# A change to a kernel

A Trainium2 kernel in Tile. Each change is traced through the code before it is run; then its result is given, and at the end why.

## The inputs

The reference program's inputs, by name, type and shape:

~~~text
x: float32 [8, 256, 128]
ctx_512: float32 [8, 1601, 64]
L0_xattn_Wq: float32 [128, 128]
L0_xattn_bq: float32 [128]
L0_xattn_Wk: float32 [64, 128]
L0_xattn_bk: float32 [128]
L0_xattn_Wv: float32 [64, 128]
L0_xattn_bv: float32 [128]
L0_xattn_Wo: float32 [128, 128]
L0_xattn_bo: float32 [128]
L0_ffn_gamma1: float32 [128]
L0_ffn_Wq: float32 [128, 128]
L0_ffn_bq: float32 [128]
L0_ffn_Wdown: float32 [128, 64]
L0_ffn_bdown: float32 [64]
L0_ffn_Wup: float32 [64, 256]
L0_ffn_bup: float32 [256]
L0_ffn_Wo: float32 [128, 128]
L0_ffn_bo: float32 [128]
L0_ffn_gamma2: float32 [128]
L0_ffn_Wg: float32 [128, 8]
L0_ffn_bg: float32 [8]
L0_ffn_We: float32 [8, 128, 128]
L1_xattn_Wq: float32 [128, 1024]
L1_xattn_Wk: float32 [64, 1024]
L1_xattn_Wv: float32 [64, 1024]
L1_xattn_Wo: float32 [1024, 128]
L1_xattn_bo: float32 [128]
L1_ffn_w1: float32 [512, 128]
L1_ffn_conv_w: float32 [512, 1, 3]
L1_ffn_conv_b: float32 [512]
L1_ffn_w2: float32 [128, 512]
L2_xattn_Wq: float32 [128, 128]
L2_xattn_bq: float32 [128]
L2_xattn_Wk: float32 [64, 128]
L2_xattn_bk: float32 [128]
L2_xattn_Wv: float32 [64, 128]
L2_xattn_bv: float32 [128]
L2_ffn_macro_w: float32 [128, 4]
L2_ffn_micro_w: float32 [4, 128, 2]
L2_ffn_gate_w: float32 [8, 128, 256]
L2_ffn_up_w: float32 [8, 128, 256]
L2_ffn_down_w: float32 [8, 256, 128]
L3_xattn_Wq: float32 [128, 128]
L3_xattn_Wkv: float32 [256, 64]
L3_xattn_Wo: float32 [128, 128]
L3_ffn_gate_w: float32 [32, 128]
L3_ffn_gate_bias: float32 [32]
L3_ffn_w_gate: float32 [32, 64, 128]
L3_ffn_w_up: float32 [32, 64, 128]
L3_ffn_w_down: float32 [32, 128, 64]
L3_ffn_sh_gate: float32 [128, 128]
L3_ffn_sh_up: float32 [128, 128]
L3_ffn_sh_down: float32 [128, 128]
~~~

## The kernel

This version passes the check below. Parts that the changes do not touch are left out, as marked.

~~~python
from contextlib import ExitStack, contextmanager
import concourse.bass as bass
import concourse.tile as tile
from concourse import mybir
from concourse.masks import make_identity
from concourse._compat import with_exitstack
F32 = mybir.dt.float32
F32R = mybir.dt.float32r
AF = mybir.ActivationFunctionType
ALU = mybir.AluOpType
AX = mybir.AxisListType
P = 128
D = 128
DC = 64
NB = 8
LQ = 256
QT = LQ // P
LK = 1601
NC = (LK + P - 1) // P
LAST = LK - (NC - 1) * P
MAGIC = 12582912.0
TAKEN = -3.0e38
KW = LK + 1
RING = 4
@with_exitstack
def decoder_kernel(ctx: ExitStack, tc: tile.TileContext, a: dict, out: bass.AP):
    nc = tc.nc
    PS = bass.MemoryType.PSUM
    const = ctx.enter_context(tc.tile_pool(name="const", bufs=1))
# ... lines 30 to 36 left out
    def psum(**bufs):
        with ExitStack() as es:
            for n, k in bufs.items():
                ps[n] = es.enter_context(tc.tile_pool(name=f"ps_{n}", bufs=k, space=PS))
            yield
            ps.clear()
    def pm():
        return ps["m"].tile([P, 512], F32, tag="m", name="pm")
    def po():
        return ps["o"].tile([P, 512], F32, tag="o", name="o")
# ... lines 47 to 66 left out
    ident = const.tile([P, P], F32, name="ident")
# ... lines 68 to 96 left out
    X = []
# ... lines 98 to 102 left out
    wait.append(True)
# ... lines 104 to 130 left out
    b1o = rows("L1_xattn_bo", D)
    w1r = load("L1_ffn_w1", [P, 4, D], a["L1_ffn_w1"].rearrange("(c p) d -> p c d", p=P))
    cw = load("L1_ffn_conv_w", [P, 4, 3], a["L1_ffn_conv_w"].rearrange("(c p) o k -> p c (o k)", p=P))
    cb = const.tile([P, 4, 1], F32, name="conv_b")
    dma(out=cb, in_=a["L1_ffn_conv_b"].rearrange("(c p o) -> p c o", p=P, o=1))
    w2r = load("L1_ffn_w2", [P, 4, P], a["L1_ffn_w2"].rearrange("d (c p) -> d c p", p=P))
# ... lines 137 to 142 left out
    b2v = rows("L2_xattn_bv", D)
# ... lines 144 to 162 left out
    def flip(dst, src):
        m, n = src.shape
        pt = pm()
        nc.tensor.transpose(pt[0:n, 0:m], src, ident[0:m, 0:m])
        nc.scalar.copy(dst, pt[0:n, 0:m])
    def flip_tokens(pool, src, name, gamma=None):
        pt = pm()
        for j in range(QT):
            nc.tensor.transpose(pt[:, j * P:(j + 1) * P], src[:, j, :], ident)
        t = pool.tile([P, LQ], F32, tag=name, name=name)
        if gamma is None:
            nc.vector.tensor_copy(t, pt[:, 0:LQ])
        else:
            nc.vector.tensor_scalar(t, pt[:, 0:LQ], gamma, None, ALU.mult)
        return t
    def layernorm(pool, b):
        st = pool.tile([P, QT, 6], F32, tag="ln_st", name="ln_st")
        mv = pool.tile([P, QT, 2], F32, tag="ln_mv", name="ln_mv")
        rs = pool.tile([P, QT], F32, tag="ln_rs", name="ln_rs")
        y = pool.tile([P, QT, D], F32, tag="ln_y", name="ln_y")
        for j in range(QT):
            nc.vector.bn_stats(st[:, j, :], X[b][:, j, :])
        for j in range(QT):
            nc.vector.bn_aggr(mv[:, j, :], st[:, j, :])
        nc.scalar.activation(rs, mv[:, :, 1], AF.Sqrt, bias=eps_ln, scale=1.0)
        nc.vector.reciprocal(rs, rs)
        for j in range(QT):
            nc.vector.tensor_scalar(y[:, j, :], X[b][:, j, :], mv[:, j, 0:1], rs[:, j:j + 1],
                                    ALU.subtract, ALU.mult)
        return y
    def layernorm_all(pool, bs=range(NB)):
        n = len(bs)
        st = pool.tile([P, n, QT, 6], F32, name=f"la_st{n}")
        mv = pool.tile([P, n, QT, 2], F32, name=f"la_mv{n}")
        rs = pool.tile([P, n, QT], F32, name=f"la_rs{n}")
        for i, b in enumerate(bs):
            for j in range(QT):
                nc.vector.bn_stats(st[:, i, j, :], X[b][:, j, :])
        for i in range(n):
            for j in range(QT):
                nc.vector.bn_aggr(mv[:, i, j, :], st[:, i, j, :])
        nc.scalar.activation(rs, mv[:, :, :, 1], AF.Sqrt, bias=eps_ln, scale=1.0)
        nc.vector.reciprocal(rs, rs)
        return mv[:, :, :, 0], rs
    def normalise(pool, b, mean, rs):
        y = pool.tile([P, QT, D], F32, tag="ln_y", name="ln_y")
        for j in range(QT):
            nc.vector.tensor_scalar(y[:, j, :], X[b][:, j, :], mean[:, j:j + 1], rs[:, j:j + 1],
                                    ALU.subtract, ALU.mult)
        return y
    def normalise_of(pool, b, stats):
        return normalise(pool, b, stats[0][:, b, :], stats[1][:, b, :])
    I32 = mybir.dt.int32
    def guess(pool, x, name):
        r = pool.tile([P, x.shape[-1]], F32, tag=name, name=name)
        i = r.bitcast(I32)
        nc.vector.tensor_scalar(i, x.bitcast(I32), 1, None, ALU.logical_shift_right)
        nc.vector.tensor_scalar(i, i, -1, 0x5f3759df, ALU.mult, ALU.add)
        return r
    def refine(pool, r, x, name, eng=nc.gpsimd):
        t = pool.tile([P, x.shape[-1]], F32, tag=name, name=name)
        for _ in range(3):
            eng.tensor_tensor(t, r, r, ALU.mult)
            eng.tensor_tensor(t, t, x, ALU.mult)
            eng.tensor_scalar(t, t, -0.5, 1.5, ALU.mult, ALU.add)
            eng.tensor_tensor(r, r, t, ALU.mult)
    def moments(pool, b):
        st = pool.tile([P, QT, 6], F32, tag="mo_st", name="mo_st")
        mv = pool.tile([P, QT, 2], F32, tag="mo_mv", name="mo_mv")
        var = pool.tile([P, QT], F32, tag="mo_var", name="mo_var")
        for j in range(QT):
            nc.vector.bn_stats(st[:, j, :], X[b][:, j, :])
        for j in range(QT):
            nc.vector.bn_aggr(mv[:, j, :], st[:, j, :])
        nc.vector.tensor_scalar(var, mv[:, :, 1], 1e-5, None, ALU.add)
        return mv[:, :, 0], var
    def deviation(pool, b):
        mean, var = moments(pool, b)
# ... lines 241 to 253 stand in the diff
            es.enter_context(psum(s=4, t=2, o=1, m=1))
            es.enter_context(tc.manual_schedule())
            A = one.tile([P, n_heads, 2, DC], F32, name="A")
            B = one.tile([P, n_heads, D], F32, name="B")
            ct, v, y, yT, q, own = {}, {}, {}, {}, {}, {}
            def load_batch(b):
                ct[b] = two.tile([P, KW], F32R, tag="ct", name="ct")
                nc.sync.dma_start(out=ct[b].bitcast(F32), in_=ctd[b])
                v[b] = two.tile([P, NC, DC], F32, tag="v", name="v")
                load_context(v[b], b)
            load_batch(0)
# ... lines 265 to 293 stand in the diff
                yT[b] = flip_tokens(two, y[b], "yT")
            def query(b, h):
                pt = pm()
                nc.tensor.matmul(pt[:, 0:LQ], lhsT=A[:, h, :, :].rearrange("p s c -> p (s c)"), rhs=yT[b],
                                 start=True, stop=True)
                hi, lo = q[b, h] = [two.tile([P, LQ], F32R, tag=n, name=n) for n in ("qh", "ql")]
                src = pt[:, 0:LQ]
                if bias is None:
                    return (lambda: nc.scalar.copy(hi, src),
                            lambda: nc.vector.tensor_tensor(lo, src, hi.bitcast(F32), ALU.subtract))
                qb, kb, kb0 = bias
                for j in range(QT):
                    nc.tensor.matmul(pt[:, LQ + j:LQ + j + 1], lhsT=yT[b][:, j * P:(j + 1) * P], rhs=kb,
                                     start=True, stop=True)
                def low():
                    nc.vector.scalar_tensor_tensor(lo, src, qb, hi.bitcast(F32), ALU.add, ALU.subtract)
                    own[b] = two.tile([P, QT], F32, tag="own", name="own")
                    nc.vector.tensor_scalar(own[b], pt[:, LQ:LQ + QT], kb0, None, ALU.add)
                return lambda: nc.scalar.activation(hi, src, AF.Identity, bias=qb, scale=1.0), low
            jobs = [(b, h, j) for b in range(NB) for h in range(n_heads) for j in range(QT)]
            per_b = n_heads * QT
            st, e, ls, tail = {}, {}, {}, {}
            BANK = [(at, min(512, LK - at)) for at in range(0, LK, 512)]
            def scores(n, c):
                b, h, j = jobs[n]
                st[n, c] = ps["s"].tile([P, 512], F32, tag="s", name="st")
                at, w = 512 * c, min(512, KW - 512 * c)
                for i in range(2):
                    nc.tensor.matmul(st[n, c][:, 0:w], lhsT=q[b, h][i][:, j * P:(j + 1) * P],
                                     rhs=ct[b][:, at:at + w], start=(i == 0), stop=(i == 1))
            def maximum(n, c):
                if c == 0:
                    ls[n] = two.tile([P, 12], F32, tag="ls", name="ls", bufs=3)
                nc.vector.tensor_reduce(ls[n][:, c:c + 1], st[n, c][:, 0:BANK[c][1]], AX.X, ALU.max)
# ... lines 328 to 341 left out
            def turn(n, i):
                t = ps["t"].tile([P, 512], F32, tag="t", name="t")
                p = turned[n, i] = two.tile([P, 512], F32, tag="pt", name="pt", bufs=5)
                cs = range(4 * i, min(4 * i + 4, NC))
                m = P if cs[-1] < NC - 1 else LAST
                for c in cs:
                    nc.tensor.transpose(t[0:m, (c - 4 * i) * P:(c - 4 * i + 1) * P], e[n][:, c * P:c * P + m], ident)
                w = P * len(cs)
                (nc.scalar.copy if i < 2 else nc.vector.tensor_copy)(p[0:m, 0:w], t[0:m, 0:w])
            o = {}
            def values(n, cs):
                b, h, j = jobs[n]
                if cs[0] == 0:
                    o[n] = po()
                for c in cs:
                    m = P if c < NC - 1 else LAST
                    half = slice(DC * (c % 2), DC * (c % 2) + DC)
                    nc.tensor.matmul(o[n][half, 0:P], lhsT=v[b][0:m, c, :],
                                     rhs=turned[n, c // 4][0:m, (c % 4) * P:(c % 4 + 1) * P],
                                     start=(c < 2), stop=(c >= NC - 2))
            def sums(n):
                nc.vector.tensor_reduce(ls[n][:, 9:10], ls[n][:, 5:9], AX.X, ALU.add)
                nc.vector.reciprocal(ls[n][:, 9:10], ls[n][:, 9:10])
            def take(n):
                tail[n] = two.tile([P, P], F32, tag="os", name="os")
                nc.scalar.copy(tail[n], o[n][:, 0:P])
# ... lines 368 to 370 left out
            def add(n):
                b, h, j = jobs[n]
                nc.vector.scalar_tensor_tensor(X[b][:, j, :], o[n][:, P:P + D], ls[n][:, 9:10], X[b][:, j, :],
                                               ALU.mult, ALU.add)
            last = len(jobs) - 1
            loads, measures, starts, beside = {}, {}, {}, {}
            for b in range(NB):
# ... lines 378 to 388 stand in the diff
                        load_batch(b)
                    for b in measures.get(n, []):
                        measure(b)
                    for b in starts.get(n, []):
                        start_batch(b)
                        turn_y(b)
            for f in (*query(0, 0), *query(*jobs[2][0:2])):
# ... lines 396 to 400 left out
            for n, (b, h, j) in enumerate(jobs):
                more = n < last
                for k in loads.get(n, []):
                    load_batch(k)
                if more:
# ... lines 406 to 408 left out
                turn(n, 0)
                turn(n, 1)
# ... lines 411 to 413 left out
                for k in measures.get(n, []):
                    measure(k)
                for k in starts.get(n, []):
                    start_batch(k)
                    turn_y(k)
                if j == 1 and n + 3 <= last:
                    for f in query(*jobs[n + 3][0:2]):
                        f()
                if more:
                    exponentials(n + 1)
# ... lines 424 to 439 stand in the diff
        hb = mask.shape[1]
        mk = two.tile([P, hb, DC], F32, tag="mk", name="mk")
        nc.vector.tensor_tensor(mk, wkT[:, None, :].to_broadcast([P, hb, DC]),
                                mask[:, :, None].to_broadcast([P, hb, DC]), ALU.mult)
        pt = pm()
        pv = pt[:, 0:hb * DC].rearrange("p (h c) -> p h c", c=DC)
        nc.tensor.matmul(pt[:, 0:hb * DC], lhsT=wqT, rhs=mk.rearrange("p h c -> p (h c)"), start=True, stop=True)
        for s in range(2):
            nc.vector.tensor_scalar(A[:, h0:h0 + hb, s, :], pv, scale, None, ALU.mult)
        mv = two.tile([P, hb, 2, DC], F32, tag="mv", name="mv")
# ... lines 450 to 452 left out
        pt = po()
# ... lines 454 to 457 left out
    def maps1(one, two, A, B):
        def part(k):
            qk1, ov1 = big["1"]
            wqT = two.tile([P, P], F32, tag="wqT", name="wqT")
            wkT = two.tile([P, DC], F32, tag="wkT", name="wkT")
            wvT = two.tile([P, DC], F32, tag="wvT", name="wvT")
            pt = ps["t"].tile([P, 512], F32, tag="t", name="t")
            nc.tensor.transpose(pt[:, 0:P], qk1[:, k, :], ident)
            nc.tensor.transpose(pt[:, P:P + DC], qk1[0:DC, 8 + k, :], ident[0:DC, 0:DC])
            nc.tensor.transpose(pt[:, P + DC:2 * P], ov1[0:DC, 8 + k, :], ident[0:DC, 0:DC])
            nc.scalar.copy(wqT, pt[:, 0:P])
            nc.scalar.copy(wkT, pt[:, P:P + DC])
            nc.scalar.copy(wvT, pt[:, P + DC:2 * P])
            fold(two, A, B, 2 * k, wqT, wkT, wvT, ov1[:, k, :], heads2, 64 ** -0.5)
        return [lambda k=k: part(k) for k in range(8)]
    def maps2(one, two, A, B):
        def whole():
            wqT, wkT = (two.tile([P, P], F32, tag=n, name=n) for n in ("wqT", "wkT"))
# ... lines 476 to 491 left out
    def narrow(wq, wkT, wvT, wo, bq, bk, bv, bo, first):
        scale = 8 ** -0.5
        with ExitStack() as es:
            one = es.enter_context(tc.tile_pool(name="na1", bufs=1))
            two = es.enter_context(tc.tile_pool(name="na2", bufs=2))
# ... lines 497 to 505 left out
            y, yT, ct, raw, khl, qhl, od, sums, rs, ot, stats = ({} for _ in range(11))
# ... lines 507 to 535 left out
            def make_ct(b, ahead=False):
                nat = {}
                def cut(at, w):
# ... lines 539 to 541 left out
                    dst, src = n[0:m, 0:c1 - c0, :, :], raw[b][0:m, c0:c1, :]
# ... lines 543 to 548 left out
                def turn(at, w):
                    pt = bank()
                    c0 = at // P
                    for c in range(c0, -(-(at + w) // P)):
                        m = P if c < NC - 1 else LAST
                        nc.tensor.transpose(pt[:, c * P - at:c * P - at + m],
                                            nat[at][0:m, c - c0, :, :].rearrange("p s d -> p (s d)").bitcast(F32),
                                            ident[0:m, 0:m])
                    nc.scalar.copy(ct[b][:, at:at + w], pt[:, 0:w])
                    if at + w == LK:
                        nc.scalar.copy(ct[b][:, LK:KW], pt[:, w - 1:w])
                        nc.sync.dma_start(out=ctd[b], in_=ct[b].bitcast(F32))
# ... lines 561 to 583 left out
            def make_y(b, ahead=False):
                mean, rstd = stats[b]
# ... lines 586 to 592 left out
            def turn_y(b):
                pt = bank()
                for j in range(QT):
                    nc.tensor.transpose(pt[:, j * P:(j + 1) * P], y[b][:, j, :], ident)
                yT[b] = one.tile([P, LQ], F32, name="yT")
                nc.scalar.copy(yT[b], pt[:, 0:LQ])
# ... lines 599 to 624 left out
            def place(n, t, spread=False):
                b, i = divmod(n, 4)
                src = slice(32 * i + 16 * t, 32 * i + 16 * t + 16)
# ... lines 628 to 666 left out
            def finish(b):
                def invert(x):
                    if x == 0:
                        rs[b] = one.tile([P, LQ], F32, name="rs")
                        ot[b] = one.tile([P, LQ], F32, name="ot")
                    at = slice(x * P, (x + 1) * P)
# ... lines 673 to 732 left out
            before = []
            steps = (NC + 1) // 2
            more = maxima(1)
            for n in range(units):
# ... lines 737 to 745 left out
                done = 0
                beside = []
# ... lines 748 to 786 left out
                def values(c, e, cell=cell, i=i, v=v, b=b):
# ... lines 788 to 790 left out
                    for g in range(4):
                        h = 4 * i + g
                        at = 2 * D * c + 32 * (h // 2) + 2 * (h % 2)
                        nc.tensor.matmul(cell["o"][32 * g:32 * g + 32, :], lhsT=v[0:m, at:at + 32],
                                         rhs=e[0:m, g, c % 2, :], start=(c == 0), stop=(c == NC - 1))
                    if c == NC - 1:
                        os = two.tile([P, LQ], F32, tag="os", name="os")
                        nc.scalar.copy(os, cell["o"])
                        at = slice(32 * i, 32 * i + 32)
                        nc.sync.dma_start(out=od[b][at, :], in_=os[0:P:4, :])
                        nc.sync.dma_start(out=sums[b][at, :], in_=os[1:P:4, :])
                for p in range(steps):
                    e = two.tile([P, 4, 2, LQ], F32, tag="e", name="e")
                    for t in range(2):
                        score(p, t, e)
                        if before:
                            before.pop(0)()
                        while beside and (beside[0][0] * 2 * steps < 2 * p + t + 1 or p * t == steps - 1):
                            beside.pop(0)[1]()
                        for f in ms[done:due[2 * p + t]]:
                            f()
                        done = due[2 * p + t]
                    before = [lambda c=c, e=e, values=values: values(c, e)
                              for c in range(2 * p, min(2 * p + 2, NC))]
            for f in before + finish(NB - 1):
# ... lines 816 to 823 left out
    def attn3():
        def flipped(i):
            def make(pb, t):
                pt = pb()
                nc.tensor.matmul(pt[:, 0:P], lhsT=w3kv[:, i, :, :].rearrange("p s d -> p (s d)"), rhs=ident,
                                 start=True, stop=True)
                nc.vector.tensor_copy(t, pt[:, 0:P])
            return make
        with tc.tile_pool(name="w3", bufs=1) as p:
            w3qT, w3oT = (p.tile([P, P], F32, name=n) for n in ("w3qT", "w3oT"))
            with psum(m=2):
# ... lines 835 to 841 stand in the diff
        def tile_(name, shape):
            t[name] = p.tile(shape, F32, tag=f"f0_{name}", name=f"f0_{name}")
            return t[name]
        def both(n):
            return [slice(j * n, (j + 1) * n) for j in range(QT)]
        def turn(name):
            pt = t["pt"] = pm()
            for j, to in enumerate(both(P)):
                nc.tensor.transpose(pt[:, to], t[name][:, j, :], ident)
        def tokens_times(name, w, n):
            pt = t["pt"] = pm()
            for at, to in zip(both(P), both(n)):
                nc.tensor.matmul(pt[:, to], lhsT=t[name][:, at], rhs=w, start=True, stop=True)
        def plus(name, n, other):
            nc.vector.tensor_tensor(tile_(name, [P, QT, n]), t["pt"][:, 0:QT * n].rearrange("p (j d) -> p j d", d=n),
                                    other, ALU.add)
# ... lines 858 to 863 left out
        def mean_square():
            nc.vector.tensor_scalar(t["ss"], t["ss"], 1.0 / D, 1e-6, ALU.mult, ALU.add)
            t["rs"] = guess(p, t["ss"], "f0_rs")
        def scaled(name, to):
            refine(p, t["rs"], t["ss"], "f0_nt")
            out = tile_(to, [P, QT, D])
            for j in range(QT):
                nc.gpsimd.tensor_scalar(out[:, j, :], t[name][:, j, :], t["rs"][:, j:j + 1], None, ALU.mult)
        def first_moments():
            t["mean"], t["var"] = moments(p, b)
            t["rv"] = guess(p, t["var"], "f0_rv")
        def evict(name, gamma=None):
            out = tile_(name, [P, LQ])
            nc.scalar.activation(out, t["pt"][:, 0:LQ], AF.Copy if gamma is None else AF.Identity,
                                 scale=1.0 if gamma is None else gamma)
        def down():
            t["pt"] = pm()
            nc.tensor.matmul(t["pt"][0:64, 0:LQ], lhsT=wdn, rhs=t["hT"], start=True, stop=True)
        def down_bias():
            nc.scalar.activation(tile_("dT", [64, LQ]), t["pt"][0:64, 0:LQ], AF.Identity, bias=bdn, scale=1.0)
        def fold_sum(out, pr, n):
            m = pr.shape[1]
            while n > 1:
                n //= 2
                to = out if n == 1 else p.tile([P, 1024], F32, tag=f"f0_half{m * n}", name="half")[:, 0:m * n]
                if n > 1:
                    to = to.rearrange("p (m d) -> p m d", d=n)
                    nc.gpsimd.tensor_tensor(to, pr[:, :, 0:n], pr[:, :, n:2 * n], ALU.add)
                else:
                    nc.gpsimd.tensor_tensor(to, pr[:, :, 0], pr[:, :, 1], ALU.add)
# ... lines 894 to 900 stand in the diff
            flat = pr.rearrange("p (m c) -> p m c", c=shape[3])
            if fast:
                nc.vector.tensor_reduce(out, flat, AX.X, ALU.add)
            else:
                fold_sum(out, flat, shape[3])
        def among_heads():
            att = tile_("att", [P, QT * H, H])
            for j in range(QT):
                qj = t["q"][:, j, :].rearrange("p (h d) -> p h d", d=HD)
                kj = t["kv"][:, j, :].rearrange("p (g s d) -> p g s d", s=2, d=HD)[:, :, 0, :]
                products(att[:, j * H:(j + 1) * H, :].rearrange("p h g -> p (h g)"), j, [P, H, H, HD],
                         qj[:, :, None, :], kj[:, None, :, :])
        def of_values():
            mix = tile_("mix", [P, QT, D])
            for j in range(QT):
                aj = t["att"][:, j * H:(j + 1) * H, :]
                vj = t["kv"][:, j, :].rearrange("p (g s d) -> p s d g", s=2, d=HD)[:, 1, :, :]
                products(mix[:, j, :], j, [P, H, HD, H], aj[:, :, None, :], vj[:, None, :, :])
        def largest(name, n):
            m = t[name].shape[1]
            nc.vector.tensor_reduce(tile_(name + "_m", [P, m]), t[name], AX.X, ALU.max)
# ... lines 922 to 924 left out
        def inverse(name):
            nc.vector.tensor_reduce(t[name + "_m"], t[name], AX.X, ALU.add)
            nc.vector.reciprocal(t[name + "_m"], t[name + "_m"])
        def gates():
            plus("gate", E, rows_of(bfg, E))
            largest("gate", E)
            combine(nc.vector, "gate", E, ALU.subtract)
        def mixture(j, i):
            t["pt"] = pm()
            nc.tensor.matmul(t["pt"], lhsT=t["h2T"][:, j * P:(j + 1) * P],
                             rhs=wfe[:, 4 * i:4 * i + 4, :].rearrange("d e f -> d (e f)"), start=True, stop=True)
        def weigh(j, i):
            for e in range(4):
                nc.vector.scalar_tensor_tensor(X[b][:, j, :], t["pt"][:, e * D:(e + 1) * D],
                                               t["gate"][:, j, 4 * i + e:4 * i + e + 1], X[b][:, j, :],
                                               ALU.mult, ALU.add)
        def y2_done():
            scaled("y2", "h2")
            nc.gpsimd.tensor_tensor(X[b], X[b], t["y2"], ALU.add)
        def exponent(name, s):
            nc.scalar.activation(t[name], t[name], AF.Exp, scale=s)
        steps = {
            0: dict(dve=first_moments, pool=lambda: refine(p, t["rv"], t["var"], "f0_nt")),
            1: dict(dve=lambda: t.update(y=normalise(p, b, t["mean"], t["rv"])), act=lambda: squares("y")),
            2: dict(dve=mean_square, pool=lambda: scaled("y", "h")),
            3: dict(pe=lambda: turn("h"), act=lambda: evict("hT", g1),
                    pool=lambda: nc.gpsimd.tensor_tensor(tile_("yb", [P, QT, D]), t["y"], rows_of(bfo, D), ALU.add)),
            4: dict(pe=lambda: tokens_times("hT", wfq, D), dve=lambda: plus("q", D, rows_of(bfq, D))),
            5: dict(pe=down, act=down_bias),
            6: dict(pe=lambda: tokens_times("dT", wup, 2 * D), dve=lambda: plus("kv", 2 * D, rows_of(bup, 2 * D)),
                    pool=among_heads),
            10: dict(dve=lambda: largest("att", H), pool=lambda: combine(nc.gpsimd, "att", H, ALU.subtract)),
            11: dict(act=lambda: exponent("att", scale)),
            12: dict(dve=lambda: inverse("att"), pool=lambda: (combine(nc.gpsimd, "att", H, ALU.mult), of_values())),
            17: dict(pe=lambda: turn("mix"), act=lambda: evict("mixT")),
            18: dict(pe=lambda: tokens_times("mixT", wfo, D), dve=lambda: plus("y2", D, t["yb"]),
                     act=lambda: squares("y2")),
            19: dict(dve=mean_square, pool=y2_done),
            20: dict(pe=lambda: turn("h2"), act=lambda: evict("h2T", g2)),
            21: dict(pe=lambda: tokens_times("h2T", wfg, E), dve=gates, act=lambda: exponent("gate", 1.0)),
            22: dict(pe=lambda: mixture(0, 0),
                     dve=lambda: (inverse("gate"), combine(nc.vector, "gate", E, ALU.mult), weigh(0, 0))),
        }
# ... lines 968 to 975 stand in the diff
        nc.vector.tensor_scalar(sm[:, 0:1], pt[:, 0:1], 1.0 / (P * 512), 1e-5, ALU.mult, ALU.max)
# ... lines 977 to 1043 stand in the diff
    def first_k(pool, s, n, k, tri):
        big_ = [P, T, n, n]
        mine = s[:, :, :, None].to_broadcast(big_)
        other = s[:, :, None, :].to_broadcast(big_)
        gt = pool.tile(big_, F32, tag=f"gt{n}", name="gt")
        eq = pool.tile(big_, F32, tag=f"eq{n}", name="eq")
        for t in range(T):
# ... lines 1051 to 1057 left out
        m = chosen[0] = pool.tile([P, T, n], F32, tag=f"first{n}", name="first")
        nc.vector.tensor_reduce(m, gt, AX.X, ALU.add)
        nc.vector.tensor_scalar(m, m, float(k), None, ALU.is_lt)
    def route2(pool, s):
# ... lines 1062 to 1064 left out
        nc.vector.reciprocal(r, r)
        nc.vector.tensor_tensor(r, r, macro, ALU.mult)
        sm = pool.tile([P, T, 4], F32, name="sm")
        nc.vector.tensor_tensor(sm, micro[:, :, :, 0], micro[:, :, :, 1], ALU.add)
        nc.vector.tensor_scalar(sm, sm, 1e-9, None, ALU.add)
        nc.vector.reciprocal(sm, sm)
# ... lines 1071 to 1076 left out
        for e in range(2):
            nc.vector.tensor_tensor(cv[:, :, :, e], micro[:, :, :, e], sm, ALU.mult)
            nc.vector.tensor_tensor(cv[:, :, :, e], cv[:, :, :, e], full, ALU.mult)
        yield comb
    def route3(pool, s):
        E, G, W = 32, 8, 4
        sc = pool.tile([P, T, E], F32, name="sc")
# ... lines 1084 to 1112 left out
        sm = pool.tile([P, T], F32, name="sm")
# ... lines 1114 to 1119 left out
    def make_sel(sel, n_e):
        wide = 2048 // n_e
# ... lines 1122 to 1126 left out
    def experts(wr, n_r, route, n_e, wg, wu, wd, sel, shared):
        W = T * P
        LAG = 6
        with ExitStack() as es:
            one = es.enter_context(tc.tile_pool(name="exw", bufs=1))
# ... lines 1132 to 1141 left out
            yT, combT, act, o = {}, {}, {}, {}
            def prepare(k):
                fast = k == 0
# ... lines 1145 to 1148 left out
                var = p.tile([P, T], F32, name="var")
# ... lines 1150 to 1156 left out
                rs = guess(p, var, "ex_rs")
# ... lines 1158 to 1169 left out
                yT[k] = p.tile([P, W], F32, name="yT")
# ... lines 1171 to 1206 left out
            def down(k, c):
                if c == 0:
                    o[k] = po()
                nc.tensor.matmul(o[k], lhsT=chunks[c][2], rhs=act.pop((k, c)), start=(c == 0), stop=(c == nch - 1))
# ... lines 1211 to 1249 left out
    def prepare3():
        raw, turned = {}, {}
        pats = (("gate", "e i h -> (e i) h"), ("up", "e i h -> (e i) h"), ("down", None))
        def fetch(n):
            name, pat = pats[n]
            t = raw[n] = bigtile(f"raw_{name}", tag="pair", bufs=2)
            if pat is None:
                nc.sync.dma_start(out=t.rearrange("h c (e i) -> h (c e) i", e=2),
                                  in_=a[f"L3_ffn_w_{name}"].rearrange("e h i -> h e i"))
            else:
                nc.sync.dma_start(out=t, in_=a[f"L3_ffn_w_{name}"].rearrange(pat).rearrange("(c p) h -> p c h", p=P))
        def turn(n, c):
            if c == 0:
                turned[n] = bigtile(f"T{n}", tag="pair", bufs=2)
            pt = pm()
            for i in range(4):
                nc.tensor.transpose(pt[:, i * P:(i + 1) * P], raw[n][:, c + i, :], ident)
            nc.scalar.copy(turned[n][:, c:c + 4, :].rearrange("p c m -> p (c m)"), pt)
            if c == 12:
                nc.sync.dma_start(out=w3d[n], in_=turned[n])
        def others():
            flip(wr3, wr3r)
            for i in range(3):
                flip(shr[:, i, :], shr[:, i, :])
        def selection():
            t = bigtile("sel3", tag="pair", bufs=2)
            make_sel(t[0:DC], 32)
            nc.sync.dma_start(out=sel3d, in_=t[0:DC])
        parts = []
        for n in range(3):
            parts.append(lambda n=n: fetch(n))
            parts += [lambda n=n, c=c: turn(n, c) for c in range(0, 16, 4)]
        return parts + [others, selection]
    wr3 = const.tile([P, 32], F32, name="L3_routes")
    def select2():
        sel = bigtile("sel2", F32R, tag="pair", bufs=2)
        ones_and_zeros = bigtile("sel2_raw", tag="pair", bufs=2)
        make_sel(ones_and_zeros[0:DC], 8)
        nc.scalar.copy(sel[0:DC], ones_and_zeros[0:DC])
        nc.gpsimd.memset(sel[DC:P].bitcast(F32), 0.0)
        return sel
    def ffn3():
        w = [bigtile(f"w3_{i}") for i in range(3)]
        sel = bigtile("sel3", F32R, tag="pair", bufs=1)
        nc.gpsimd.memset(sel[DC:P].bitcast(F32), 0.0)
        for c in range(0, 16, 4):
            for i in range(2):
                nc.sync.dma_start(out=w[i][:, c:c + 4, :], in_=w3d[i][:, c:c + 4, :])
            if c == 4:
                nc.sync.dma_start(out=sel[0:DC].bitcast(F32), in_=sel3d)
                nc.sync.dma_start(out=w[2], in_=w3d[2])
        experts(wr3, 32, route3, 32, *w, sel, shr)
# ... lines 1302 to 1312 stand in the diff
        ffn3()
    for b in range(NB):
        nc.sync.dma_start(out=out[b].rearrange("(j p) d -> p j d", p=P), in_=X[b])
_OUT = (NB, LQ, D)
def build(shapes):
    import concourse.bacc as _bacc
    nc = _bacc.Bacc("TRN2", target_bir_lowering=False, num_devices=1)
    a = {n: nc.dram_tensor(f"in_{n}", s, F32, kind="ExternalInput").ap() for n, s in shapes.items()}
# ... lines 1321 to 1324 left out
def kernel(**inputs):
    import numpy as _np
    from concourse.bass_utils import run_bass_kernel_spmd as _run
    arrays = {f"in_{n}": _np.ascontiguousarray(v) for n, v in inputs.items()}
    nc = build({n: v.shape for n, v in inputs.items()})
    r = _run(nc, [arrays], core_ids=[0])
    return r.results[0]["out_0"]
~~~

## The check

Each version is built for the chip and then run in the instruction-level simulator with its race detector on. The run must end, and the outputs must be finite and agree with the reference within bounds. A version can fail by a data race, a semaphore race, a deadlock, NaN or inf, wrong values, a read of memory that it has not written, or a refusal by the build. The simulator fills memory that was never written with NaN and refuses most reads of bytes that still belong to an earlier tile. Tile gives a tile its slot at its first write; tiles of one tag take their slots in the order in which the code first writes them, while other ready work may be reordered; a deadlock over slots is found when the kernel is built.

## Change 1, to the kernel above

~~~diff
--- before.py
+++ after.py
@@ -241,13 +241,19 @@
         rs = guess(pool, var, "dv_rs")
         refine(pool, rs, var, "dv_t")
         return mean, rs
+    EARLY, LATE = ("pe", "act0", "dve"), ("act", "pool")
+    def run(steps, names):
+        for name in names:
+            for step in steps:
+                if name in step:
+                    step[name]()
     def split(hi, lo, src):
         nc.scalar.copy(hi, src)
         nc.vector.tensor_tensor(lo, src, hi.bitcast(F32), ALU.subtract)
     def split_biased(hi, lo, src, bias):
         nc.scalar.activation(hi, src, AF.Identity, bias=bias, scale=1.0)
         nc.vector.scalar_tensor_tensor(lo, src, bias, hi.bitcast(F32), ALU.add, ALU.subtract)
-    def wide(n_heads, make_maps, bo, before=None):
+    def wide(n_heads, make_maps, bo, before=None, extra=None):
         with ExitStack() as es:
             one = es.enter_context(tc.tile_pool(name="wi1", bufs=1))
             two = es.enter_context(tc.tile_pool(name="wi2", bufs=2))
@@ -265,29 +271,30 @@
             steps = {}
             if before is not None:
                 bp = es.enter_context(tc.tile_pool(name="before", bufs=1))
-                steps = {b: before(bp, b) for b in range(NB)}
+                steps = {b: before(bp, b) for b in range(1, NB)}
             with tc.tile_pool(name="fold", bufs=2) as fp:
+                if before is not None:
+                    steps[0] = before(bp, 0, fp)
                 bias = None
                 maps = make_maps(one, fp, A, B)
                 if steps:
                     todo = [steps[0][k] for k in sorted(steps[0])]
                     for x, step in enumerate(todo):
-                        for ph in ("pe", "dve", "act", "pool"):
-                            if ph in step:
-                                step[ph]()
+                        run([step], EARLY + LATE)
                         for f in maps[x * len(maps) // len(todo):(x + 1) * len(maps) // len(todo)]:
                             bias = f() or bias
                 else:
                     for f in maps:
                         bias = f() or bias
+            more_steps = extra(es) if extra is not None else {}
+            for n in sorted(more_steps):
+                if n < 0:
+                    run(more_steps[n], EARLY + LATE)
             stats = {}
-            if before is None:
-                everything = layernorm_all(one)
             def measure(b):
-                if before is not None:
-                    stats[b] = deviation(two, b)
+                stats[b] = deviation(two, b)
             def start_batch(b):
-                y[b] = normalise(two, b, *stats[b]) if before is not None else normalise_of(two, b, everything)
+                y[b] = normalise(two, b, *stats[b])
                 if bo is not None:
                     nc.gpsimd.tensor_tensor(X[b], X[b], bo[:, None, :].to_broadcast([P, QT, D]), ALU.add)
             def turn_y(b):
@@ -378,11 +385,13 @@
                 first = b * per_b
                 if b:
                     loads.setdefault(first - max(2, per_b // 2), []).append(b)
-                measures.setdefault(first - 6, []).append(b)
-                starts.setdefault(first - 4, []).append(b)
+                measures.setdefault(first - min(6, 2 + per_b), []).append(b)
+                starts.setdefault(first - min(4, 1 + per_b), []).append(b)
                 if b and steps:
                     for k, step in steps[b].items():
                         beside.setdefault(first - per_b + k, []).append(step)
+            for n, more in more_steps.items():
+                beside.setdefault(n, []).extend(more)
             for n in sorted({*loads, *measures, *starts}):
                 if n < 0:
                     for b in loads.get(n, []):
@@ -424,16 +433,10 @@
                 turn(n, 2)
                 turn(n, 3)
                 sums(n)
-                for ph in ("pe", "dve"):
-                    for step in beside.get(n, []):
-                        if ph in step:
-                            step[ph]()
+                run(beside.get(n, []), EARLY)
                 values(n, range(NC))
                 take(n)
-                for ph in ("act", "pool"):
-                    for step in beside.get(n, []):
-                        if ph in step:
-                            step[ph]()
+                run(beside.get(n, []), LATE)
             project(last)
             add(last)
     def fold(two, A, B, h0, wqT, wkT, wvT, wo, mask, scale):
@@ -835,7 +838,7 @@
                 flip(w3qT, w3q)
                 flip(w3oT, w3o)
             narrow(w3qT, flipped(0), flipped(1), w3oT, None, None, None, None, False)
-    def ffn0(p, b):
+    def ffn0(p, b, fast_pool=None):
         H, HD, E = 16, 8, 8
         scale = HD ** -0.5
         t = {}
@@ -894,7 +897,8 @@
                 pr = to
         def products(out, j, shape, x, y):
             fast = b == 0 and j == 1
-            pr = p.tile([P, H * H * HD], F32, tag=f"f0_pr{fast}", name="pr")
+            pr = (fast_pool if fast else p).tile([P, H * H * HD], F32, tag=f"f0_pr{fast}", name="pr",
+                                                 bufs=1)
             (nc.vector if fast else nc.gpsimd).tensor_tensor(
                 pr.rearrange("p (a b c) -> p a b c", b=shape[2], c=shape[3]), x.to_broadcast(shape), y.to_broadcast(shape),
                 ALU.mult)
@@ -968,8 +972,7 @@
         for k, (j, i) in ((23, (0, 1)), (24, (1, 0)), (25, (1, 1))):
             steps[k] = dict(pe=lambda j=j, i=i: mixture(j, i), dve=lambda j=j, i=i: weigh(j, i))
         return steps
-    def ternary(one, w, name):
-        sm = one.tile([P, 2], F32, tag=name, name=name)
+    def ternary(w, sm, scaled):
         nc.vector.tensor_reduce(sm[:, 0:1], w, AX.X, ALU.add, apply_absolute_value=True)
         pt = pm()
         nc.tensor.matmul(pt[:, 0:1], lhsT=ones, rhs=sm[:, 0:1], start=True, stop=True)
@@ -977,67 +980,137 @@
         nc.vector.reciprocal(sm[:, 1:2], sm[:, 0:1])
         nc.vector.tensor_scalar(w, w, sm[:, 1:2], MAGIC, ALU.mult, ALU.add)
         nc.vector.tensor_scalar(w, w, MAGIC, -1.0, ALU.subtract, ALU.max)
-        nc.vector.tensor_scalar(w, w, 1.0, sm[:, 0:1], ALU.min, ALU.mult)
-    def scales(pool, src, n, name):
-        sc = pool.tile([P, 2, n], F32, tag=name, name=name)
-        nc.vector.tensor_reduce(sc[:, 1, :], src, AX.X, ALU.max, apply_absolute_value=True)
-        nc.vector.tensor_scalar(sc[:, 1, :], sc[:, 1, :], 1e-5, None, ALU.max)
-        nc.vector.reciprocal(sc[:, 0, :], sc[:, 1, :])
-        nc.vector.tensor_scalar(sc[:, 0, :], sc[:, 0, :], 127.0, None, ALU.mult)
-        nc.vector.tensor_scalar(sc[:, 1, :], sc[:, 1, :], 1.0 / 127.0, None, ALU.mult)
-        return sc
-    def ffn1(beside):
-        with ExitStack() as es:
-            one = es.enter_context(tc.tile_pool(name="f1w", bufs=1))
-            p = es.enter_context(tc.tile_pool(name="f1", bufs=2))
-            ternary(one, w1r.rearrange("p c d -> p (c d)"), "sm1")
-            ternary(one, w2r.rearrange("p c d -> p (c d)"), "sm2")
-            w1T = one.tile([P, 4, P], F32, name="w1T")
-            w2T = one.tile([P, 4, D], F32, name="w2T")
+        nc.vector.tensor_scalar(w, w, 1.0, sm[:, 0:1] if scaled else None, ALU.min, *([ALU.mult] if scaled else []))
+    sm12 = const.tile([P, 2, 2], F32, name="sm12")
+    w2T = const.tile([P, 4, D], F32R, name="w2T")
+    magic = const.tile([P, 2], F32, name="magic")
+    nc.vector.memset(magic[:, 0:1], MAGIC)
+    nc.vector.memset(magic[:, 1:2], -MAGIC)
+    def ffn1_weights():
+        t = {}
+        def turn(w):
+            t["pt"] = pm()
             for c in range(4):
-                flip(w1T[:, c, :], w1r[:, c, :])
-                flip(w2T[:, c, :], w2r[:, c, :])
-            for b in range(NB):
-                y = layernorm(p, b)
-                sc = scales(p, y, QT, "sc")
-                for j in range(QT):
-                    nc.vector.tensor_scalar(y[:, j, :], y[:, j, :], sc[:, 0, j:j + 1], MAGIC, ALU.mult, ALU.add)
-                    nc.vector.tensor_scalar(y[:, j, :], y[:, j, :], MAGIC, -128.0, ALU.subtract, ALU.max)
-                    nc.vector.tensor_scalar(y[:, j, :], y[:, j, :], 127.0, sc[:, 1, j:j + 1], ALU.min, ALU.mult)
-                yT = flip_tokens(p, y, "yT")
-                g = p.tile([P, 4, LQ], F32, name="g")
+                nc.tensor.transpose(t["pt"][:, c * P:(c + 1) * P], w[:, c, :], ident)
+        def take(dst):
+            nc.scalar.copy(dst.rearrange("p c d -> p (c d)"), t["pt"])
+        def flat(w):
+            return w.rearrange("p c d -> p (c d)")
+        return [dict(pe=lambda: ternary(flat(w1r), sm12[:, 0, :], True)),
+                dict(pe=lambda: ternary(flat(w2r), sm12[:, 1, :], False)),
+                dict(pe=lambda: turn(w1r), act=lambda: take(w1r)),
+                dict(pe=lambda: turn(w2r), act=lambda: take(w2T))]
+    def ffn1(p, b):
+        t = {}
+        def scales(at, src, half):
+            sc = t["sc"] = p.tile([P, 2, QT], F32, name="f1_sc") if at[0] == 0 else t["sc"]
+            up, dn = (sc[:, i, at[0]:at[-1] + 1] for i in range(2))
+            nc.vector.tensor_reduce(dn, src, AX.X, ALU.max, apply_absolute_value=True)
+            nc.vector.tensor_scalar(dn, dn, 0.5 if half else 1.0, 1e-5, ALU.mult, ALU.max)
+            nc.vector.reciprocal(up, dn)
+            nc.vector.tensor_scalar(up, up, 63.5 if half else 127.0, None, ALU.mult)
+            if half:
+                nc.vector.tensor_scalar(dn, dn, 1.0 / 127.0, sm12[:, 1, 0:1], ALU.mult, ALU.mult)
+            else:
+                nc.vector.tensor_scalar(dn, dn, 1.0 / 127.0, None, ALU.mult)
+        def start():
+            t["mean"], t["var"] = moments(p, b)
+            t["rs"] = guess(p, t["var"], "f1_rs")
+        def norm():
+            refine(p, t["rs"], t["var"], "f1_nt")
+            y = t["y"] = p.tile([P, QT, D], F32, name="f1_y")
+            for j in range(QT):
+                nc.gpsimd.tensor_scalar(y[:, j, :], X[b][:, j, :], t["mean"][:, j:j + 1], t["rs"][:, j:j + 1],
+                                        ALU.subtract, ALU.mult)
+        def quantise():
+            y, sc = t["y"], t["sc"]
+            for j in range(QT):
+                nc.gpsimd.tensor_scalar(y[:, j, :], y[:, j, :], sc[:, 0, j:j + 1], MAGIC, ALU.mult, ALU.add)
+                nc.gpsimd.tensor_scalar(y[:, j, :], y[:, j, :], MAGIC, sc[:, 1, j:j + 1], ALU.subtract, ALU.mult)
+        def turn_y():
+            t["pt"] = pm()
+            for j in range(QT):
+                nc.tensor.transpose(t["pt"][:, j * P:(j + 1) * P], t["y"][:, j, :], ident)
+        def take_y():
+            t["yT"] = p.tile([P, LQ], F32, name="f1_yT")
+            nc.scalar.copy(t["yT"], t["pt"][:, 0:LQ])
+        def up(i):
+            if i == 0:
+                t["h"] = p.tile([P, 4, LQ], F32, name="f1_h")
+            t["pt"] = pm()
+            for x in range(2):
+                nc.tensor.matmul(t["pt"][:, x * LQ:(x + 1) * LQ], lhsT=w1r[:, 2 * i + x, :], rhs=t["yT"],
+                                 start=True, stop=True)
+        def middle(i):
+            for x in range(2):
+                c = 2 * i + x
+                nc.scalar.activation(t["h"][:, c, :], t["pt"][:, x * LQ:(x + 1) * LQ], AF.Identity,
+                                     bias=cb[:, c, :], scale=cw[:, c, 1:2])
+        def sides(i):
+            for x in range(2):
+                c = 2 * i + x
+                h, to = t["pt"][:, x * LQ:(x + 1) * LQ], t["h"][:, c, :]
+                nc.vector.scalar_tensor_tensor(to[:, 1:LQ], h[:, 0:LQ - 1], cw[:, c, 0:1], to[:, 1:LQ],
+                                               ALU.mult, ALU.add)
+                nc.vector.scalar_tensor_tensor(to[:, 0:LQ - 1], h[:, 1:LQ], cw[:, c, 2:3], to[:, 0:LQ - 1],
+                                               ALU.mult, ALU.add)
+        def tanh():
+            t["th"] = p.tile([P, 4, LQ], F32, tag="f1_th", name="f1_th")
+            nc.scalar.activation(t["th"], t["h"], AF.Tanh, scale=0.5)
+        def twice_silu():
+            nc.gpsimd.tensor_scalar(t["th"], t["th"], 1.0, None, ALU.add)
+            nc.gpsimd.tensor_tensor(t["h"], t["th"], t["h"], ALU.mult)
+        def turn_h(j):
+            t["pt"] = pm()
+            for c in range(4):
+                nc.tensor.transpose(t["pt"][:, c * P:(c + 1) * P], t["h"][:, c, j * P:(j + 1) * P], ident)
+        def round_(j):
+            if j == 0:
+                t["r"] = p.tile([P, QT, 512], F32, tag="f1_th", name="f1_r")
+            nc.scalar.activation(t["r"][:, j, :], t["pt"], AF.Identity, bias=magic[:, 0:1], scale=t["sc"][:, 0, j:j + 1])
+        def turn_r(j):
+            t["pt"] = pm()
+            for c in range(4):
+                nc.tensor.transpose(t["pt"][:, c * P:(c + 1) * P], t["r"][:, j, c * P:(c + 1) * P], ident)
+        def take_r(j):
+            if j == 0:
+                t["rT"] = p.tile([P, QT, 512], F32R, name="f1_rT")
+            nc.scalar.activation(t["rT"][:, j, :], t["pt"], AF.Identity, bias=magic[:, 1:2], scale=1.0)
+        def down():
+            t["pt"] = pm()
+            for j in range(QT):
                 for c in range(4):
-                    pt = pm()
-                    h = pt[:, 0:LQ]
-                    nc.tensor.matmul(h, lhsT=w1T[:, c, :], rhs=yT, start=True, stop=True)
-                    t = p.tile([P, LQ], F32, tag="conv", name="conv")
-                    nc.vector.tensor_scalar(t, h, cw[:, c, 1:2], cb[:, c, :], ALU.mult, ALU.add)
-                    nc.vector.scalar_tensor_tensor(t[:, 1:LQ], h[:, 0:LQ - 1], cw[:, c, 0:1], t[:, 1:LQ],
-                                                   ALU.mult, ALU.add)
-                    nc.vector.scalar_tensor_tensor(t[:, 0:LQ - 1], h[:, 1:LQ], cw[:, c, 2:3], t[:, 0:LQ - 1],
-                                                   ALU.mult, ALU.add)
-                    nc.scalar.activation(g[:, c, :], t, AF.Silu)
-                for j in range(QT):
-                    pt = pm()
-                    for c in range(4):
-                        nc.tensor.transpose(pt[:, c * P:(c + 1) * P], g[:, c, j * P:(j + 1) * P], ident)
-                    sc = scales(p, pt.rearrange("p (o m) -> p o m", o=1), 1, "sc2")
-                    r = p.tile([P, 512], F32, name="r")
-                    nc.vector.tensor_scalar(r, pt, sc[:, 0, :], MAGIC, ALU.mult, ALU.add)
-                    nc.vector.tensor_scalar(r, r, MAGIC, -128.0, ALU.subtract, ALU.max)
-                    nc.vector.tensor_scalar(r, r, 127.0, sc[:, 1, :], ALU.min, ALU.mult)
-                    pt = pm()
-                    for c in range(4):
-                        nc.tensor.transpose(pt[:, c * P:(c + 1) * P], r[:, c * P:(c + 1) * P], ident)
-                    rT = p.tile([P, 4, P], F32, name="rT")
-                    nc.scalar.copy(rT.rearrange("p c t -> p (c t)"), pt)
-                    o = po()
-                    for c in range(4):
-                        nc.tensor.matmul(o[:, 0:D], lhsT=rT[:, c, :], rhs=w2T[:, c, :],
-                                         start=(c == 0), stop=(c == 3))
-                    nc.vector.tensor_tensor(X[b][:, j, :], o[:, 0:D], X[b][:, j, :], ALU.add)
-                for f in beside[b * len(beside) // NB:(b + 1) * len(beside) // NB]:
-                    f()
+                    nc.tensor.matmul(t["pt"][:, j * D:(j + 1) * D], lhsT=t["rT"][:, j, c * P:(c + 1) * P],
+                                     rhs=w2T[:, c, :], start=(c == 0), stop=(c == 3))
+        def done():
+            for j in range(QT):
+                nc.vector.scalar_tensor_tensor(X[b][:, j, :], t["pt"][:, j * D:(j + 1) * D], t["sc"][:, 1, j:j + 1],
+                                               X[b][:, j, :], ALU.mult, ALU.add)
+        return [dict(dve=start, pool=norm),
+                dict(dve=lambda: scales((0, 1), t["y"], False), pool=quantise),
+                dict(pe=turn_y, act=take_y),
+                dict(pe=lambda: up(0), act0=lambda: middle(0), dve=lambda: sides(0)),
+                dict(pe=lambda: up(1), act0=lambda: middle(1), dve=lambda: sides(1)),
+                dict(act=tanh, pool=twice_silu),
+                dict(pe=lambda: turn_h(0), dve=lambda: scales((0,), t["pt"], True), act=lambda: round_(0)),
+                dict(pe=lambda: turn_h(1), dve=lambda: scales((1,), t["pt"], True), act=lambda: round_(1)),
+                dict(pe=lambda: turn_r(0), act=lambda: take_r(0)),
+                dict(pe=lambda: turn_r(1), act=lambda: take_r(1)),
+                dict(pe=down, dve=done)]
+    F1_AT = (3, 5, 7, 8, 9, 10, 13, 14, 15, 16, 26)
+    def beside1(es):
+        p = es.enter_context(tc.tile_pool(name="f1", bufs=1))
+        at = {27 + i: [step] for i, step in enumerate(ffn1_weights())}
+        for b in range(NB - 1):
+            for k, step in zip(F1_AT, ffn1(p, b)):
+                at.setdefault(32 * (b + 1) + k, []).append(step)
+        free = [k for k in range(32) if k not in F1_AT]
+        for k, f in zip(free, prepare3()):
+            at[32 * (NB - 1) + k] = [dict(pe=f)]
+        return at
+    def beside2(es):
+        p = es.enter_context(tc.tile_pool(name="f1", bufs=1))
+        return {i - 3: [step] for i, step in enumerate(ffn1(p, NB - 1))}
     T = 4
     NBLK = NB // 2
     chosen = [None]
@@ -1302,11 +1375,9 @@
     attn0()
     with tc.tile_pool(name="big", bufs=1) as big["pool"]:
         load12()
-        wide(16, maps1, b1o, ffn0)
-        with psum(s=2, o=2, m=2):
-            ffn1(prepare3())
+        wide(16, maps1, b1o, ffn0, beside1)
         sel2 = select2()
-        wide(1, maps2, b2v)
+        wide(1, maps2, b2v, None, beside2)
         experts(wr2, 12, route2, 8, *big["2"], sel2, None)
     attn3()
     with tc.tile_pool(name="big3", bufs=1) as big["pool"]:
~~~

### Trace

1. Hunks, in order.
 - `run`, `EARLY`, `LATE` are added; `wide` gains `extra`.
 - `steps[0]` is built with `fp`, and the f0_pr tile of batch 0, j=1 moves from pool "before" to pool "fold".
 - `layernorm_all` gives way to `deviation(two, b)` in both `wide` calls.
 - `measures` and `starts` move to `first - min(6, 2 + per_b)` and `first - min(4, 1 + per_b)`.
 - `more_steps` joins `beside`.
 - `ternary` takes `sm` and `scaled`. New const tiles: `sm12`, `w2T` (F32R), `magic`.
 - `ffn1` becomes 11 steps in a bufs=1 pool "f1", using PSUM tag "m" (one bank inside `wide`).
 - `beside1` places seven batches and `prepare3`; `beside2` places batch 7.
 - The standalone `ffn1` and its `psum(s=2, o=2, m=2)` go.

2. Does each query still find its yT in `wide(1, ...)`? Here per_b=2, so measure is at 2b-4 and start at 2b-3.
 - Batch 0 gives -4 and -3, batch 1 gives -2 and -1. All are negative and run before `query(0, 0)` and `query(*jobs[2][0:2])`.
 - Batch 2 starts at n=1. At n=1, j=1, `query(*jobs[4][0:2])` needs `yT[2]`, and `starts.get(n)` stands above the query in the same trip.
 - Batch 7 has measure at 10, start at 11, query at n=11. The order holds to the end.
 - For 16 heads the offsets stay 6 and 4.

3. Is X[b] complete when it is measured?
 - `beside1` puts batch b at 32(b+1)+3 to 32(b+1)+26. Batch 0 runs at 35..58, batch 6 at 227..250; the last job is 255.
 - The call of `add` inside the loop is in left-out lines, so its exact trip is not visible. The start step lies three trips into the next batch.
 - Batch 7 goes to `beside2`: keys -3..7. Keys -3, -2, -1 run before the loop and 0..7 inside it; `done` at 7 precedes `measure(7)` at 10. `start_batch(7)` adds `b2v` only at 11, after normalising.
 - No batch is missed or done twice.

4. Key collisions: weights sit at 27..30, before the first ffn1 step at 35. `at[32 * (NB - 1) + k]` assigns rather than appends, but `free` excludes F1_AT, so batch 6's steps survive. `free` has 32-11=21 entries; `prepare3` has 3*5+2=17 parts, so `zip` drops none.

5. With tag "m" at one slot, can a second `pm()` be written before the first one's last reader? That would block PE on a reader traced later.
 - ffn0's steps with `pe` are 3, 4, 5, 6, 17, 18, 20..25. ffn1's with `pe` fall at 7, 8, 9, 13, 14, 15, 16, 26. The sets are disjoint.
 - At shared trips 3, 5 and 10 ffn1 has no pe entry.
 - `act` readers such as `round_(0)` run in LATE of the same n. Between, `values` and `take` use `o[n]`, not "m".
 - Queries and `turn_y` evict before EARLY. `ternary` and `prepare3`'s `turn` read their bank inside the same callable, and `flip` does too.
 - At n=29 and 30 `turn` and `take` pair within one n. In each trip of the loop, one "m" tile is open at a time.

6. bufs=1 tags in "f1".
 - f1_sc: the first tile is last read by `quantise` (step 1). The second is created by `scales((0,), ...)` at step 6, kept for `(1,)` because `at[0]` is 1, and read by `done`.
 - f1_th holds th [128,4,256] and then r [128,2,512], both 4096 B per partition. `twice_silu` reads th at offset 10, r is first written at 13, and r's input already depends on that Pool result.
 - f1_rT lives 15..26 and is rewritten a batch later. Every reuse follows the old tile's last access in the code's order, so no slot cycle forms.

7. Fold pool: is f0_pr used after "fold" closes? `fast = b == 0 and j == 1`, and all of `steps[0]` runs in the loop inside the `with`. For b≥1 `fast` is false, so `fast_pool=None` is never dereferenced.

8. Space.
 - H*H*HD*4 = 8192 B leaves "before" for "fold". "f1" holds about 1+1+4+4+4 KiB plus small tiles, about 14.3 KiB, opened after "fold" has closed.
 - "fold" shows 0.5+0.25+0.25+0.5+1 KiB, doubled to 5 KiB, plus the 8 KiB. Its end largely pays for "f1".
 - Const grows by about 2 KiB. The total needs left-out pools and cannot be formed; some risk remains.

9. Arithmetic.
 - `w1r` is transposed to PSUM and copied back into itself: blocks are 128x128, and the ACT copy follows the PE reads in the data order. `lhsT=w1r[:, 2 * i + x, :]` is then the old w1T.
 - (tanh(h/2)+1)*h is 2*silu(h). With dn = 0.5*max and up = 63.5/dn, the product is silu*127/dn. dn/127*`sm12[:, 1, 0:1]` restores both scales, with w2 left at -1, 0, 1.
 - The lost clips do nothing to values already bounded by 127 in magnitude.
 - `round_` relies on one fp32 sum with MAGIC; the Trainium skill states that ScalarE's scale and bias act as one fused multiply-add. MAGIC+127 fits fp32, and the fp32 transpose carries it. `take_r` subtracts MAGIC before F32R, so only small integers are rounded.

10. Operand rules. `rT` and `w2T` are both F32R, each written as F32R by ScalarE. `h` in `sides`, and `done`, have one PSUM tensor plus one SBUF tensor. Per the skill page on PSUM, GpSimd cannot touch it; `norm`, `quantise` and `twice_silu` use only SBUF tiles. `down` opens two start groups in one bank, but j=0 is complete before j=1's start clears the bits, and the data stay.

11. New reads. `magic` is memset at definition. `sm12[:, 0, :]` and `[:, 1, :]` are written at 27 and 28, long before use. All columns 0..255 of `h` are written by `middle` (`act0`) before `sides` (`dve`), as EARLY's order states. `t["pt"]` is looked up when each callable runs, after `pe`.

12. `prepare3` beside attention: raw and T tiles alternate in the two "pair" slots, and each needed release (turns, store) is traced earlier. The SP queue has no attention load left by then: the last `load_batch` is at 224-16=208. Which tag `load12` uses is left out.

13. Weighing: the riskiest access is the single "m" bank shared by two feed-forward streams, queries and attention. The placement `F1_AT = (3, 5, 7, 8, 9, 10, 13, 14, 15, 16, 26)` closes it, with readers in the same trip. Remaining doubts are SBUF space and hidden lines. The forecast is a pass.

Verdict before the run: it passes the check (chance of passing: 80 in 100).

### Result

The version passed the check. It also gave the right result on a Trainium2 chip.

## Why change 1 passed

A near version deadlocked:

~~~text
DeadlockException: Deadlock detected!
Tile pm_27974 (needed by I-27975, InstMatmult from kernel.py::1338) is waiting for a slot of tag 'm' of pool 'ps_m' (bufs=1); all of that tag's slots are held by pm_27969.
If the tiles on a line above must be live at the same time, raise bufs= for their tag or give some of them another tag.
  line 1399, in kernel: nc = build({n: v.shape for n, v in inputs.items()})
  line 1392, in build: with tile.TileContext(nc) as tc:
~~~

From that version to this one:

~~~diff
--- before.py
+++ after.py
@@ -1105,6 +1105,7 @@
             for k, step in zip(F1_AT, ffn1(p, b)):
                 at.setdefault(32 * (b + 1) + k, []).append(step)
-        for i, f in enumerate(prepare3()):
-            at.setdefault(200 + 3 * i, []).append(dict(pe=f))
+        free = [k for k in range(32) if k not in F1_AT]
+        for k, f in zip(free, prepare3()):
+            at[32 * (NB - 1) + k] = [dict(pe=f)]
         return at
     def beside2(es):
~~~

`psum(s=4, t=2, o=1, m=1)` leaves one slot for every `pm()` in `wide`. `run` calls all `pe` entries of a trip before any `dve` or `act` entry, so two `pe` entries that each take an "m" bank in one trip can break it if the first bank is read by a later phase. The passing code puts `prepare3` at `32 * (NB - 1) + k` = 224 + k with k from `free`, which skips `F1_AT`; ffn0 has no batch left there, since batch 7's steps end at 192 + 25 = 217.

The near version used `200 + 3 * i`. At i=0 it lands on 200 = 192 + 8, but that part is `fetch`, which takes no bank. At i=2 it lands on 206 = 192 + 14, batch 5's `turn_h(1)` trip, likely the pair named. `turn_h(1)` fills `pm_27969`; `turn(0, 4)` then wants `pm_27974`. The four ids between them suit four transposes. The held bank's last reader, `round_(1)`, is traced on ScalarE behind that same `turn`'s `nc.scalar.copy`, which reads the bank still waited for: a cycle. The message supplies the one-slot rule and the holder; the code supplies the order.

The trace in hindsight. The forecast was right. Step 5 decided it: ffn0's and ffn1's `pe` trips are disjoint, and 29 and 30 are clear. It closes `prepare3` only by "read their bank inside the same callable", which does not stop an earlier open bank from blocking it. Step 4 found the `free` line but credited it only with keeping batch 6's steps.

False, step 13: "The placement `F1_AT = (3, 5, 7, 8, 9, 10, 13, 14, 15, 16, 26)` closes it". The near version also zips `F1_AT` and deadlocked; `free` together with the 224 base closes it for `prepare3`.

False in part, step 1: `layernorm_all` does not give way "in both `wide` calls". The call with `before` already used `deviation(two, b)`, so only `wide(1, ...)` changes there. The forecast did not rest on it.

Recounted and sound: 17 parts, 21 free trips, keys -3..7, load at 208. The pass settles step 8's space doubt and steps 3 and 12, which rested partly on left-out lines.

To carry over. When steps are interleaved by trip number over a one-slot PSUM tag, list for each trip every entry that takes a bank, the added ones included, and where a second one is taken before the first bank's last reader is issued, check that this reader does not stand behind work that needs the second bank.
